# A change to a kernel

A Trainium2 kernel in raw Bass. Each change is traced through the code before it is run; then its result is given, and at the end why.

## The inputs

From the reference program:

~~~python
kernel_name = 'mk_xattn_ffn_d1_seqx_r8_70d7e3'
~~~

The reference program's inputs, by name, type and shape:

~~~text
x: float32 [128, 64, 128]
ctx_1024: float32 [128, 64, 128]
L0_xattn_W_diff: float32 [128, 128]
L0_xattn_b_diff: float32 [128]
L0_xattn_ln_g: float32 [128]
L0_xattn_ln_b: float32 [128]
L0_xattn_W1: float32 [512, 128]
L0_xattn_b1: float32 [512]
L0_xattn_W2: float32 [128, 512]
L0_xattn_b2: float32 [128]
L0_ffn_weight: float32 [128, 128]
L0_ffn_bias: float32 [128]
~~~

## The kernel

This version passes the check below.

~~~python
from contextlib import ExitStack
import concourse.bass as bass
from concourse import mybir
F32 = mybir.dt.float32
F32R = mybir.dt.float32r
BF16 = mybir.dt.bfloat16
F16 = mybir.dt.float16
F8 = mybir.dt.float8e4
ALU = mybir.AluOpType
ACT = mybir.ActivationFunctionType
AX = mybir.AxisListType
P = 128
LN_EPS = 1e-5
PROB_EPS = 1e-8
TANH_GAIN, TANH_SHIFT = 0.499, 0.5
E4M3FN_MAX = 448.0
E4M3_SAFE = 128.0
class Chunk:
    def __init__(self, half, odd, lag, chunks):
        self.n = 2 * half + (odd - lag)
        self.pair = half + (odd - lag) // 2
        self.buf = (odd - lag) % 2
        self.live = not isinstance(half, int) or 0 <= self.n < chunks
def wait(eng, sem, count):
    if isinstance(count, int) and count <= 0:
        return
    eng.wait_ge(sem, count)
def is_chunk(k, n):
    return isinstance(k.n, int) and k.n == n
def run_steps(eng, chunks, last_lag, step):
    first = (last_lag + 3) // 2
    for n in range(2 * first):
        step(lambda lag, n=n: Chunk(n // 2, n % 2, lag, chunks))
    with eng.Fori(first, chunks // 2) as half:
        for odd in range(2):
            step(lambda lag, odd=odd: Chunk(half, odd, lag, chunks))
    for n in range(chunks, chunks + last_lag):
        step(lambda lag, n=n: Chunk(n // 2, n % 2, lag, chunks))
def xattn_ffn_kernel(nc, x, ctx_in, W_diff, b_diff, ln_g, ln_b, W1, b1, W2, b2, Wf, bf, out):
    B, S, D = x.shape
    HID = W1.shape[0]
    HB = HID // P
    assert D == P and 2 * S == P
    T = B * S // P
    G = 4
    C = G * D
    NC = T // G
    EPW = 256
    x_d = x.rearrange("b s d -> (b s) d").rearrange("(c t p) d -> c p t d", t=G, p=P)
    ctx_d = ctx_in.rearrange("b s d -> (b s) d").rearrange("(c t p) d -> c p t d", t=G, p=P)
    out_d = out.rearrange("b s d -> (b s) d").rearrange("(c t p) d -> c p t d", t=G, p=P)
    with ExitStack() as ctx:
        def sb(name, shape, dt=F32):
            return ctx.enter_context(nc.sbuf_tensor(name, shape, dt))
        def sem(name):
            return ctx.enter_context(nc.semaphore(name))
        bank = [ctx.enter_context(nc.psum_tensor(f"bank{i}", [P, 512], F32)) for i in range(8)]
        X = sb("X", [P, T * D])
        TQK = sb("TQK", [P, 2 * T * D])
        TQ = TQK[:, 0:T * D]
        TK = TQK[:, T * D:2 * T * D]
        F = sb("F", [P, T * D])
        PV = sb("PV", [P, T * (D + 1)])
        SUM = sb("SUM", [P, 2 * T])
        SUMQ, SUMK = SUM[:, 0:T], SUM[:, T:2 * T]
        NORM = sb("NORM", [P, 2 * T])
        RNORM = sb("RNORM", [P, 2 * T])
        GAINQ = sb("GAINQ", [P, T])
        GAINK = sb("GAINK", [P, T])
        HALFK = sb("HALFK", [P, T])
        SHIFT = sb("SHIFT", [P, T])
        NRATIO = sb("NRATIO", [P, T])
        LRATIO = sb("LRATIO", [P, T])
        VARF = sb("VARF", [P, T])
        RSTDF = sb("RSTDF", [P, T])
        ident = sb("ident", [P, P])
        half_c = sb("half_c", [P, 1])
        pow_c = sb("pow_c", [P, 2 * G])
        eps_c = sb("eps_c", [P, 2 * G])
        WdT = sb("WdT", [P, D])
        W1h = sb("W1h", [P, HID], F32R)
        W1l = sb("W1l", [P, HID], F32R)
        b1c = sb("b1c", [P, HB])
        b1_raw = sb("b1_raw", [P, HB])
        W2T = sb("W2T", [P, HB * D])
        Wf_raw = sb("Wf_raw", [P, D])
        Wf8 = sb("Wf8", [P, D], F8)
        WfT = sb("WfT", [P, D], BF16)
        ident8 = sb("ident8", [P, P], F8)
        rows = sb("rows", [P, 5 * D])
        bd_r, b2_r, g_r, b_r, bf_r = (rows[:, i * D:(i + 1) * D] for i in range(5))
        row_mean = sb("row_mean", [P, 1])
        g_col = sb("g_col", [P, 1])
        b_col = sb("b_col", [P, 1])
        LN_c = sb("LN_c", [P, 4 * C])
        ctx_c = LN_c[:, 0:2 * C]
        q_c = sb("q_c", [P, 2 * C])
        vT_c = sb("vT_c", [P, 2 * C])
        diff_c, dT_c = q_c, vT_c
        lT_c = sb("lT_c", [P, 2 * C])
        E_c = sb("E_c", [P, 2 * C])
        hTh = sb("hTh", [P, 2 * C], F32R)
        hTl = sb("hTl", [P, 2 * C], F32R)
        xstat = sb("xstat", [P, 2 * G * 6])
        xmv = sb("xmv", [P, 2 * G * 2])
        xgap = sb("xgap", [P, 2 * G])
        xvar = sb("xvar", [P, 2 * G])
        xrstd = sb("xrstd", [P, 2 * G])
        nrden = sb("nrden", [P, 2 * G])
        sso = sb("sso", [P, 2 * G])
        ovar = sb("ovar", [P, 2 * G])
        orstd = sb("orstd", [P, 2 * G])
        hid_c = TQ[:, 0:2 * HB * C]
        h_c = q_c
        x1_c = vT_c
        xq_c = ctx_c[:, 0:C // 2].bitcast(F8)
        xqT_c = ctx_c[:, C:2 * C].bitcast(BF16)
        r16_c = LN_c[:, 2 * C:3 * C].bitcast(F16)
        Wd_raw = E_c[:, 0:D]
        W1_raw, W1u = LN_c[:, 2 * C:2 * C + HB * D], LN_c[:, 3 * C:3 * C + HID]
        W2_raw = lT_c[:, 0:HID]
        wq = [SUM[:, :], NORM[:, :], RNORM[:, :]]
        centre = E_c[:, D:2 * D]
        VT_B, P_B = (bank[0], bank[7]), (bank[1], bank[2])
        D_B, L_B, S_B, EP_B = bank[2], bank[3], (bank[4], bank[7]), ((bank[5], bank[6]), (bank[0], bank[1]))
        M1_B, M2_B, HT_B, XQ_B, FF_B = (bank[0], bank[1]), (bank[2], bank[3]), bank[4], bank[5], bank[6]
        def chunk(t, k, width=C):
            return t[:, bass.ds(k.n * width, width)] if not isinstance(k.n, int) else t[:, k.n * width:(k.n + 1) * width]
        def buf(t, k, width=C):
            return t[:, k.buf * width:(k.buf + 1) * width]
        def tile(t, k, i):
            return t[:, k.buf * C + i * D:k.buf * C + (i + 1) * D]
        def tanh_both(k):
            sides = TQK[:, :].rearrange("p (s c) -> p s c", s=2)
            at = k.n * C
            return sides[:, :, bass.ds(at, C)] if not isinstance(at, int) else sides[:, :, at:at + C]
        def ln_tile(side, k, i):
            at = (2 * k.buf + side) * C + i * D
            return LN_c[:, at:at + D]
        def tiles(ap):
            return ap.rearrange("p (t d) -> p t d", d=D)
        def per_tile(t, k, i=0, n=G):
            at = k.n * G + i
            return t[:, bass.ds(at, n)] if not isinstance(at, int) else t[:, at:at + n]
        def all_tile(t, k, i, width=D, stride=D):
            at = (k.n * G + i) * stride
            return t[:, bass.ds(at, width)] if not isinstance(at, int) else t[:, at:at + width]
        def over_tiles(row):
            return row.unsqueeze(1).broadcast_to([P, G, D])
        def over_features(col):
            return col.unsqueeze(2).broadcast_to([P, G, D])
        def pv_chunk(k):
            w = D + 1
            at = k.n * G * w
            ap = PV[:, bass.ds(at, G * w)] if not isinstance(at, int) else PV[:, at:at + G * w]
            return ap.rearrange("p (t w) -> p t w", w=w)[:, :, 0:D]
        wd_in, bd_in, bd_ready, rows_in, w_in, wf_in, consts = sem("wd_in"), sem("bd_in"), sem("bd_ready"), sem("rows_in"), sem("w_in"), sem("wf_in"), sem("consts")
        rows_ready, wd_ps, wd_sb, w_ps, w_sb = (
            sem("rows_ready"), sem("wd_ps"), sem("wd_sb"), sem("w_ps"), sem("w_sb"))
        b1_ps, w_done, wf_step, wf_q, wf_ps, wf_sb, fb_ready, e_zero = (
            sem("b1_ps"), sem("w_done"), sem("wf_step"), sem("wf_q"), sem("wf_ps"), sem("wf_sb"),
            sem("fb_ready"), sem("e_zero"))
        x_in = [sem(f"x_in{i}") for i in range(2)]
        ctx_sem = [sem(f"ctx_in{i}") for i in range(2)]
        x_bn, x_halves, x_terms = sem("x_bn"), sem("x_halves"), sem("x_terms")
        x_var, x_rstd, xb_ready = sem("x_var"), sem("x_rstd"), sem("xb_ready")
        q_ready, qb_ready, pq_ready = sem("q_ready"), sem("qb_ready"), sem("pq_ready")
        tanh_k, tanh_q = sem("tanh_k"), sem("tanh_q")
        vT_ps, vT_sb, P_ps, P_sb = sem("vT_ps"), sem("vT_sb"), sem("P_ps"), sem("P_sb")
        norms, lratio = sem("norms"), sem("lratio")
        kscaled = sem("kscaled")
        kpart, ln_ready, diff_ready, lr_ready = sem("kpart"), sem("ln_ready"), sem("diff_ready"), sem("lr_ready")
        dT_ps, dT_sb, lT_ps, lT_sb = sem("dT_ps"), sem("dT_sb"), sem("lT_ps"), sem("lT_sb")
        s_ps, e_ready, ep_ps, rden, f_ready = sem("s_ps"), sem("e_ready"), sem("ep_ps"), sem("rden"), sem("f_ready")
        fvar_ready = sem("fvar_ready")
        h_ready, hT_ps, hi_ready, lo_ready = sem("h_ready"), sem("hT_ps"), sem("hi_ready"), sem("lo_ready")
        m1_ps, gelu_ready, m2_ps, o_ready = sem("m1_ps"), sem("gelu_ready"), sem("m2_ps"), sem("o_ready")
        fln_ready, frstd, ovar_ready, oeps_ready, orstd_ready = (
            sem("fln_ready"), sem("frstd"), sem("ovar_ready"), sem("oeps_ready"), sem("orstd_ready"))
        xn_ready, x1_ready, x1_bn, x1_halves, x1_terms, x1_var, x1_rstd = (
            sem("xn_ready"), sem("x1_ready"), sem("x1_bn"), sem("x1_halves"), sem("x1_terms"), sem("x1_var"),
            sem("x1_rstd"))
        x1b_ready, xq_ready, xqT_ps, xqT_sb, ff_ps, r16_ready, y_ready = (
            sem("x1b_ready"), sem("xq_ready"), sem("xqT_ps"), sem("xqT_sb"), sem("ff_ps"), sem("r16_ready"),
            sem("y_ready"))
        stored = sem("stored")
        row_step = sem("row_step")
        feps_ready = sem("feps_ready")
        norm_step, halfk_ready, b1_ready = sem("norm_step"), sem("halfk_ready"), sem("b1_ready")
        CONSTS = 8
        EARLY = NC - 2
        block = ctx.enter_context(nc.Block())
        @block.sync
        def _(sp):
            def load(k):
                wait(sp, tanh_k, k.n - 1)
                wait(sp, vT_ps, k.n - 1)
                sp.dma_start(tiles(buf(ctx_c, k)), ctx_d[k.n]).then_inc(ctx_sem[k.buf], 16)
                wait(sp, x_var, k.n - 1)
                sp.dma_start(tiles(chunk(X, k)), x_d[k.n]).then_inc(x_in[k.buf], 16)
            for n in range(2):
                load(Chunk(0, n, 0, NC))
            sp.dma_start(W1_raw.rearrange("p (j d) -> p j d", d=D),
                         W1.rearrange("(j p) d -> p j d", p=P)).then_inc(w_in, 16)
            sp.dma_start(W2_raw, W2).then_inc(w_in, 16)
            sp.dma_start(g_col[:, :], ln_g.unsqueeze(1), allow_slow_non_contiguous=True).then_inc(w_in, 16)
            sp.dma_start(b_col[:, :], ln_b.unsqueeze(1), allow_slow_non_contiguous=True).then_inc(w_in, 16)
            sp.dma_start(b1_raw[:, :], b1.rearrange("(j p) -> p j", p=P),
                         allow_slow_non_contiguous=True).then_inc(w_in, 16)
            for n in range(2, 4):
                load(Chunk(n // 2, n % 2, 0, NC))
            for row, vec in ((b2_r, b2), (g_r, ln_g), (b_r, ln_b), (bf_r, bf)):
                sp.dma_start(row, vec.unsqueeze(0).broadcast_to([P, D])).then_inc(rows_in, 16)
            sp.dma_start(Wf_raw[:, :], Wf).then_inc(wf_in, 16)
            with sp.Fori(2, NC // 2) as half:
                for odd in range(2):
                    load(Chunk(half, odd, 0, NC))
            def store(k):
                wait(sp, y_ready, k.n + 1)
                sp.dma_start(out_d[k.n], tiles(chunk(F, k))).then_inc(stored, 16)
            with sp.Fori(0, NC // 2) as half:
                for odd in range(2):
                    store(Chunk(half, odd, 0, NC))
            sp.wait_ge(stored, 16 * NC)
        @block.gpsimd
        def _(pool):
            pool.memset(ident[:, :], 0.0).then_inc(consts, 1)
            pool.wait_ge(consts, 1)
            pool.affine_select(out=ident[:, :], in_=ident[:, :], compare_op=ALU.not_equal, fill=1.0,
                               base=0, pattern=[[-1, P]], channel_multiplier=1).then_inc(consts, 1)
            pool.memset(pow_c[:, :], -0.5).then_inc(consts, 1)
            pool.wait_ge(consts, 3)
            pool.tensor_scalar(centre, ident[:, :], -1.0 / D, None, ALU.add).then_inc(consts, 1)
            pool.memset(eps_c[:, :], LN_EPS).then_inc(consts, 1)
            pool.tensor_copy(ident8[:, :], ident[:, :], saturate=False).then_inc(consts, 1)
            pool.memset(half_c[:, :], TANH_SHIFT).then_inc(consts, 1)
            pool.memset(PV[:, :].rearrange("p (t w) -> p t w", w=D + 1)[:, :, D:D + 1], -1.0).then_inc(consts, 1)
            def phase1(at):
                k = at(0)
                if k.live:
                    pool.wait_ge(x_var, k.n + 1)
                    wait(pool, q_ready, k.n - 1)
                    pool.tensor_tensor(buf(xrstd, k, G), buf(xvar, k, G), pow_c[:, 0:G], ALU.pow).then_inc(x_rstd, 1)
                k = at(1)
                if k.live:
                    pool.wait_ge(q_ready, k.n + 1)
                    pool.tensor_tensor(tiles(chunk(F, k)), tiles(buf(q_c, k)), over_tiles(bd_r),
                                       ALU.add).then_inc(qb_ready, 1)
                if is_chunk(k, 2):
                    pool.wait_ge(w_ps, 1)
                    pool.memset(E_c[:, :], 0.0).then_inc(e_zero, 1)
            pool.wait_ge(bd_ready, 1)
            run_steps(pool, NC, 1, phase1)
            def phase2(at):
                k = at(0)
                if k.live:
                    wait(pool, dT_ps, k.n - 1)
                    if is_chunk(k, 1):
                        pool.wait_ge(tanh_q, NC)
                        pool.wait_ge(norms, 2)
                    pool.tensor_tensor(tiles(buf(diff_c, k)), tiles(chunk(TK, k)),
                                       over_features(per_tile(GAINK, k)), ALU.mult).then_inc(kscaled, 1)
                    pool.wait_ge(kscaled, k.n + 1)
                    pool.tensor_tensor(tiles(buf(diff_c, k)), tiles(buf(diff_c, k)),
                                       over_features(per_tile(SHIFT, k)), ALU.add).then_inc(kpart, 1)
                k = at(2)
                if k.live:
                    pool.tensor_tensor(tiles(chunk(X, k)), tiles(chunk(X, k)), over_tiles(b_r),
                                       ALU.add).then_inc(xb_ready, 1)
            pool.wait_ge(norms, 1)
            pool.wait_ge(qb_ready, NC)
            pool.wait_ge(tanh_q, NC - 1)
            run_steps(pool, NC, 2, phase2)
            n = [0]
            def link(ins):
                n[0] += 1
                ins.then_inc(wf_step, 1)
                pool.wait_ge(wf_step, n[0])
            pool.wait_ge(wf_in, 16)
            link(pool.tensor_scalar(wq[0], Wf_raw[:, :], E4M3FN_MAX, -E4M3FN_MAX, ALU.min, ALU.max))
            link(pool.tensor_scalar(wq[1], wq[0], E4M3_SAFE, -E4M3_SAFE, ALU.min, ALU.max))
            link(pool.tensor_copy(Wf8[:, :], wq[1], saturate=False))
            link(pool.tensor_copy(wq[1], Wf8[:, :]))
            link(pool.tensor_scalar(wq[2], wq[0], 0.5, None, ALU.mult))
            link(pool.tensor_copy(Wf8[:, :], wq[2], saturate=False))
            link(pool.tensor_copy(wq[2], Wf8[:, :]))
            link(pool.tensor_scalar(wq[2], wq[2], 2.0, None, ALU.mult))
            link(pool.tensor_tensor(wq[0], wq[0], wq[0], ALU.mult))
            link(pool.tensor_scalar(wq[0], wq[0], E4M3_SAFE * E4M3_SAFE, None, ALU.is_gt))
            link(pool.tensor_tensor(wq[2], wq[2], wq[1], ALU.subtract))
            link(pool.tensor_tensor(wq[2], wq[2], wq[0], ALU.mult))
            pool.tensor_tensor(wq[1], wq[1], wq[2], ALU.add).then_inc(wf_q, 1)
            def phase3(at):
                k = at(4)
                if k.live:
                    pool.wait_ge(x1_ready, k.n + 1)
                    pool.tensor_tensor(tiles(chunk(F, k)), tiles(buf(x1_c, k)), over_tiles(bf_r),
                                       ALU.add).then_inc(x1b_ready, 1)
                k = at(2)
                if k.live:
                    pool.wait_ge(ovar_ready, k.n + 1)
                    wait(pool, xn_ready, k.n - 1)
                    pool.tensor_tensor(buf(ovar, k, G), buf(sso, k, G), eps_c[:, 0:G], ALU.add).then_inc(oeps_ready, 1)
                    pool.wait_ge(oeps_ready, k.n + 1)
                    pool.tensor_tensor(buf(orstd, k, G), buf(ovar, k, G), pow_c[:, 0:G], ALU.pow).then_inc(orstd_ready, 1)
                k = at(6)
                if k.live:
                    pool.wait_ge(r16_ready, k.n + 1)
                    pool.wait_ge(x1b_ready, k.n + 1)
                    pool.tensor_tensor(chunk(F, k), buf(r16_c, k), chunk(F, k), ALU.add).then_inc(y_ready, 1)
                k = at(0)
                if k.live:
                    pool.wait_ge(h_ready, k.n + 1)
                    pool.tensor_tensor(tiles(chunk(F, k)), tiles(chunk(F, k)), over_tiles(b2_r),
                                       ALU.add).then_inc(fb_ready, 1)
                k = at(3)
                if k.live:
                    pool.wait_ge(x1_var, k.n + 1)
                    wait(pool, xq_ready, k.n - 1)
                    pool.tensor_tensor(buf(xrstd, k, G), buf(xvar, k, G), pow_c[:, 0:G], ALU.pow).then_inc(x1_rstd, 1)
            late = slice(EARLY * G, NC * G)
            pool.wait_ge(fvar_ready, NC)
            pool.tensor_tensor(VARF[:, late], VARF[:, late], eps_c[:, :], ALU.add).then_inc(feps_ready, 1)
            pool.wait_ge(feps_ready, 1)
            pool.tensor_tensor(RSTDF[:, late], VARF[:, late], pow_c[:, :], ALU.pow).then_inc(frstd, 1)
            pool.wait_ge(rows_ready, 1)
            run_steps(pool, NC, 6, phase3)
        @block.scalar
        def _(act):
            act.dma_start(Wd_raw, W_diff).then_inc(wd_in, 16)
            act.dma_start(bd_r, b_diff.unsqueeze(0).broadcast_to([P, D])).then_inc(bd_in, 16)
            act.wait_ge(wd_ps, 1)
            act.activation(WdT[:, :], bank[6][:, 0:D], ACT.Copy).then_inc(wd_sb, 1)
            def phase1(at):
                k = at(0)
                if k.live:
                    act.wait_ge(ctx_sem[k.buf], 16 * (k.pair + 1))
                    for i in range(G):
                        last = act.activation(all_tile(TK, k, i), tile(ctx_c, k, i), ACT.Tanh,
                                              accum_out=per_tile(SUMK, k, i, 1))
                    last.then_inc(tanh_k, 1)
                    act.wait_ge(vT_ps, k.n + 1)
                    wait(act, P_ps, k.n - 1)
                    act.activation(buf(vT_c, k), VT_B[k.buf][:, :], ACT.Copy).then_inc(vT_sb, 1)
                k = at(1)
                if k.live:
                    act.wait_ge(P_ps, k.n + 1)
                    if is_chunk(k, 0):
                        act.wait_ge(consts, CONSTS)
                    act.activation(pv_chunk(k), tiles(P_B[k.buf][:, :]), ACT.Copy).then_inc(P_sb, 1)
                k = at(2)
                if k.live:
                    act.wait_ge(q_ready, k.n + 1)
                    for i in range(G):
                        last = act.activation(all_tile(TQ, k, i), tile(q_c, k, i), ACT.Tanh,
                                              accum_out=per_tile(SUMQ, k, i, 1))
                    last.then_inc(tanh_q, 1)
                if is_chunk(k, 0):
                    act.wait_ge(w_ps, 1)
                    act.wait_ge(w_in, 16 * 5)
                    act.activation(W1u, bank[3][:, :], ACT.Copy)
                    act.activation(W1h[:, :], bank[3][:, :], ACT.Identity, scale=g_col[:, 0:1])
                    act.activation(W2T[:, :], bank[4][:, :], ACT.Copy).then_inc(w_sb, 1)
            run_steps(act, NC, 2, phase1)
            act.preload_act_table_set("natural_log_exp_and_others")
            def upper_half(h):
                act.wait_ge(hT_ps, h.n + 1)
                wait(act, m1_ps, HB * (h.n - 1))
                act.activation(buf(hTh, h), HT_B[:, :], ACT.Copy).then_inc(hi_ready, 1)
            def phase2(at):
                k = at(0)
                if k.live:
                    wait(act, lr_ready, k.n - 1)
                    wait(act, lT_ps, k.n - 1)
                    act.activation(LN_c[:, k.buf * 2 * C:(k.buf + 1) * 2 * C].rearrange("p (s c) -> p s c", s=2),
                                   tanh_both(k), ACT.Ln, bias=half_c[:, 0:1], scale=TANH_GAIN).then_inc(ln_ready, 1)
                if is_chunk(k, 0):
                    act.wait_ge(norms, 2)
                    act.activation(LRATIO[:, :], NRATIO[:, :], ACT.Ln).then_inc(lratio, 1)
                k = at(2)
                if k.live:
                    act.wait_ge(s_ps, k.n + 1)
                    wait(act, ep_ps, k.n - 1)
                    for h in range(2):
                        rows_h = slice(h * S, (h + 1) * S)
                        last = act.activation(tiles(buf(E_c, k))[rows_h, :, rows_h],
                                              tiles(S_B[k.buf][:, :])[rows_h, :, rows_h],
                                              ACT.Exp, scale=-float(D) ** -0.5)
                    last.then_inc(e_ready, 1)
                if is_chunk(k, NC - 1):
                    act.preload_act_table_set("gelu_and_others")
                k = at(1)
                if k.live:
                    wait(act, s_ps, k.n - 1)
                    act.wait_ge(dT_ps, k.n + 1)
                    act.activation(buf(dT_c, k), D_B[:, :], ACT.Copy).then_inc(dT_sb, 1)
                    act.wait_ge(lT_ps, k.n + 1)
                    act.activation(buf(lT_c, k), L_B[:, :], ACT.Copy).then_inc(lT_sb, 1)
                k = at(3)
                if is_chunk(k, NC - 2):
                    upper_half(Chunk(0, 0, 0, NC))
                if k.live:
                    act.wait_ge(f_ready, k.n + 1)
                    for i in range(G):
                        last = act.activation(all_tile(TK, k, i), all_tile(F, k, i), ACT.Square,
                                              scale=float(D) ** -0.5, accum_out=per_tile(VARF, k, i, 1))
                    last.then_inc(fvar_ready, 1)
                if is_chunk(k, EARLY - 1):
                    cols = slice(0, EARLY * G)
                    act.wait_ge(fvar_ready, EARLY)
                    act.activation(VARF[:, cols], VARF[:, cols], ACT.Ln, bias=eps_c[:, 0:1]).then_inc(fln_ready, 1)
                    act.wait_ge(fln_ready, 1)
                    act.activation(RSTDF[:, cols], VARF[:, cols], ACT.Exp, scale=-0.5).then_inc(frstd, 1)
            act.wait_ge(w_done, 1)
            act.wait_ge(b1_ready, 1)
            act.wait_ge(e_zero, 1)
            run_steps(act, NC, 3, phase2)
            def phase3(at):
                h, m, o, q = at(0), at(1), at(2), at(5)
                def gelu(j):
                    if m.live:
                        act.wait_ge(m1_ps, HB * m.n + (j + 1))
                        if j == 0:
                            wait(act, m2_ps, m.n - 1)
                        act.activation(buf(hid_c, m, HB * C)[:, j * C:(j + 1) * C], M1_B[j % 2][:, :], ACT.Gelu,
                                       bias=b1c[:, j:j + 1]).then_inc(gelu_ready, 1)
                gelu(0)
                gelu(1)
                if is_chunk(m, 0):
                    act.wait_ge(wf_ps, 1)
                    act.activation(WfT[:, :], bank[7][:, 0:D], ACT.Copy).then_inc(wf_sb, 1)
                if h.live and not is_chunk(h, 0):
                    upper_half(h)
                if o.live:
                    act.wait_ge(o_ready, o.n + 1)
                    wait(act, oeps_ready, o.n - 1)
                    for i in range(G):
                        last = act.activation(all_tile(TK, o, i), all_tile(F, o, i), ACT.Square,
                                              scale=float(D) ** -0.5,
                                              accum_out=sso[:, o.buf * G + i:o.buf * G + i + 1])
                    last.then_inc(ovar_ready, 1)
                gelu(2)
                gelu(3)
                if q.live:
                    act.wait_ge(xqT_ps, q.n + 1)
                    wait(act, ff_ps, q.n - 1)
                    act.activation(buf(xqT_c, q), XQ_B[:, :], ACT.Copy).then_inc(xqT_sb, 1)
                    act.wait_ge(ff_ps, q.n + 1)
                    wait(act, y_ready, q.n - 1)
                    act.activation(buf(r16_c, q), FF_B[:, :], ACT.Copy).then_inc(r16_ready, 1)
            run_steps(act, NC, 5, phase3)
        @block.vector
        def _(dve):
            def centre_row(row, steps_before):
                n = steps_before
                dve.tensor_reduce(row_mean[:, :], row, AX.X, ALU.add).then_inc(row_step, 1)
                dve.wait_ge(row_step, n + 1)
                dve.tensor_scalar(row_mean[:, :], row_mean[:, :], 1.0 / D, None, ALU.mult).then_inc(row_step, 1)
                dve.wait_ge(row_step, n + 2)
                return dve.tensor_scalar(row, row, row_mean[:, :], None, ALU.subtract)
            dve.wait_ge(bd_in, 16)
            centre_row(bd_r, 0).then_inc(bd_ready, 1)
            def stats_terms(k, taken, halves):
                st = xstat[:, k.buf * G * 6:(k.buf + 1) * G * 6].rearrange("p (t s) -> p t s", s=6)
                mv = xmv[:, k.buf * G * 2:(k.buf + 1) * G * 2].rearrange("p (t s) -> p t s", s=2)
                gap = buf(xgap, k, G)
                dve.wait_ge(taken, k.n + 1)
                dve.tensor_tensor(mv, st[:, :, 1:3], st[:, :, 4:6], ALU.add)
                dve.tensor_tensor(gap, st[:, :, 1], st[:, :, 4], ALU.subtract).then_inc(halves, 1)
            def stats_halves(k, halves, terms):
                mv = xmv[:, k.buf * G * 2:(k.buf + 1) * G * 2].rearrange("p (t s) -> p t s", s=2)
                gap = buf(xgap, k, G)
                dve.wait_ge(halves, k.n + 1)
                dve.scalar_tensor_tensor(out=gap, in0=gap, scalar=0.25, in1=gap, op0=ALU.mult, op1=ALU.mult)
                dve.tensor_scalar(mv[:, :, 1], mv[:, :, 1], 1.0 / D, LN_EPS, ALU.mult, ALU.add)
                dve.tensor_scalar(mv[:, :, 0], mv[:, :, 0], 0.5, None, ALU.mult).then_inc(terms, 1)
            def stats_var(k, terms, done):
                mv = xmv[:, k.buf * G * 2:(k.buf + 1) * G * 2].rearrange("p (t s) -> p t s", s=2)
                dve.wait_ge(terms, k.n + 1)
                dve.tensor_tensor(buf(xvar, k, G), buf(xgap, k, G), mv[:, :, 1], ALU.add).then_inc(done, 1)
            def take_norms(first, end, part):
                cols, n = slice(first * G, end * G), 2 * part
                sums, norm, rnorm = (t[:, :].rearrange("p (s t) -> p s t", s=2)[:, :, cols] for t in (SUM, NORM, RNORM))
                dve.wait_ge(tanh_k, end)
                dve.wait_ge(tanh_q, end)
                dve.tensor_scalar(norm, sums, TANH_GAIN, TANH_SHIFT * D + PROB_EPS,
                                  ALU.mult, ALU.add).then_inc(norm_step, 1)
                dve.wait_ge(norm_step, n + 1)
                dve.reciprocal(rnorm, norm).then_inc(norm_step, 1)
                dve.wait_ge(norm_step, n + 2)
                dve.tensor_scalar(HALFK[:, cols], rnorm[:, 1], TANH_SHIFT, None, ALU.mult).then_inc(halfk_ready, 1)
                dve.tensor_scalar(GAINK[:, cols], rnorm[:, 1], -TANH_GAIN, None, ALU.mult)
                dve.tensor_scalar(GAINQ[:, cols], rnorm[:, 0], TANH_GAIN, None, ALU.mult)
                dve.tensor_tensor(NRATIO[:, cols], norm[:, 1], rnorm[:, 0], ALU.mult)
                dve.wait_ge(halfk_ready, part + 1)
                dve.scalar_tensor_tensor(out=SHIFT[:, cols], in0=rnorm[:, 0], scalar=TANH_SHIFT, in1=HALFK[:, cols],
                                         op0=ALU.mult, op1=ALU.subtract).then_inc(norms, 1)
                dve.wait_ge(norms, part + 1)
            def phase1(at):
                s, q, r = at(0), at(1), at(3)
                if s.live:
                    dve.wait_ge(x_in[s.buf], 16 * (s.pair + 1))
                    for i in range(G):
                        last = dve.bn_stats(xstat[:, (s.buf * G + i) * 6:(s.buf * G + i + 1) * 6], all_tile(X, s, i))
                    last.then_inc(x_bn, 1)
                if r.live:
                    dve.wait_ge(qb_ready, r.n + 1)
                    dve.wait_ge(P_sb, r.n + 1)
                    dve.tensor_tensor(tiles(chunk(F, r)), tiles(chunk(F, r)), pv_chunk(r), ALU.add).then_inc(pq_ready, 1)
                if is_chunk(q, NC - 1):
                    dve.wait_ge(w_sb, 1)
                    dve.scalar_tensor_tensor(out=W1l[:, :], in0=bank[3][:, :], scalar=g_col[:, 0:1],
                                             in1=W1h[:, :].bitcast(F32), op0=ALU.mult,
                                             op1=ALU.subtract).then_inc(w_done, 1)
                if s.live:
                    wait(dve, q_ready, s.n - 1)
                    stats_terms(s, x_bn, x_halves)
                    stats_halves(s, x_halves, x_terms)
                    stats_var(s, x_terms, x_var)
                if q.live:
                    dve.wait_ge(x_rstd, q.n + 1)
                    wait(dve, tanh_q, q.n - 1)
                    wait(dve, qb_ready, q.n - 1)
                    for i in range(G):
                        m = (q.buf * G + i) * 2
                        last = dve.tensor_scalar(tile(q_c, q, i), all_tile(X, q, i), xmv[:, m:m + 1],
                                                 xrstd[:, q.buf * G + i:q.buf * G + i + 1], ALU.subtract, ALU.mult)
                    last.then_inc(q_ready, 1)
                if is_chunk(r, EARLY - 1):
                    take_norms(0, EARLY, 0)
                    dve.wait_ge(b1_ps, 1)
                    dve.tensor_tensor(b1c[:, :], bank[5][:, 0:HB], b1_raw[:, :], ALU.add).then_inc(b1_ready, 1)
            run_steps(dve, NC, 3, phase1)
            take_norms(EARLY, NC, 1)
            def take_h(h):
                wait(dve, hT_ps, h.n - 1)
                dve.tensor_tensor(tiles(buf(h_c, h)), tiles(chunk(F, h)), over_features(per_tile(RSTDF, h)),
                                  ALU.mult).then_inc(h_ready, 1)
            def phase2(at):
                k = at(0)
                if k.live:
                    dve.wait_ge(kpart, k.n + 1)
                    for i in range(G):
                        last = dve.scalar_tensor_tensor(out=tile(diff_c, k, i), in0=all_tile(TQ, k, i),
                                                        scalar=per_tile(GAINQ, k, i, 1),
                                                        in1=tile(diff_c, k, i), op0=ALU.mult, op1=ALU.add)
                    last.then_inc(diff_ready, 1)
                    dve.wait_ge(ln_ready, k.n + 1)
                    if is_chunk(k, 0):
                        dve.wait_ge(lratio, 1)
                    for i in range(G):
                        last = dve.scalar_tensor_tensor(out=ln_tile(1, k, i), in0=ln_tile(0, k, i),
                                                        scalar=per_tile(LRATIO, k, i, 1), in1=ln_tile(1, k, i),
                                                        op0=ALU.add, op1=ALU.subtract)
                    last.then_inc(lr_ready, 1)
                k = at(2)
                if k.live:
                    dve.wait_ge(ep_ps, k.n + 1)
                    for hb in range(2):
                        o = k.buf * G + 2 * hb
                        last = dve.reciprocal(nrden[:, o:o + 2],
                                              EP_B[k.buf][hb][:, :].rearrange("p (t w) -> p t w", w=EPW)[:, :, D])
                    last.then_inc(rden, 1)
                    dve.wait_ge(rden, k.n + 1)
                    for i in range(G):
                        ep = EP_B[k.buf][i // 2][:, (i % 2) * EPW:(i % 2) * EPW + D]
                        last = dve.scalar_tensor_tensor(out=all_tile(F, k, i), in0=ep,
                                                        scalar=nrden[:, k.buf * G + i:k.buf * G + i + 1],
                                                        in1=all_tile(F, k, i), op0=ALU.mult, op1=ALU.add)
                    last.then_inc(f_ready, 1)
                if is_chunk(k, NC - 2):
                    dve.wait_ge(frstd, 1)
                    take_h(Chunk(0, 0, 0, NC))
                    dve.wait_ge(rows_in, 16 * 4)
                    centre_row(b2_r, 2).then_inc(rows_ready, 1)
            dve.wait_ge(pq_ready, NC)
            run_steps(dve, NC, 2, phase2)
            def output(o):
                if o.live:
                    dve.wait_ge(m2_ps, o.n + 1)
                    dve.wait_ge(fb_ready, o.n + 1)
                    dve.tensor_tensor(chunk(F, o), M2_B[o.buf][:, :], chunk(F, o), ALU.add).then_inc(o_ready, 1)
            def residual(x1):
                if x1.live:
                    dve.wait_ge(orstd_ready, x1.n + 1)
                    for i in range(G):
                        last = dve.scalar_tensor_tensor(out=all_tile(F, x1, i), in0=all_tile(F, x1, i),
                                                        scalar=orstd[:, x1.buf * G + i:x1.buf * G + i + 1],
                                                        in1=g_r, op0=ALU.mult, op1=ALU.mult)
                    last.then_inc(xn_ready, 1)
                    dve.wait_ge(xn_ready, x1.n + 1)
                    wait(dve, x1b_ready, x1.n - 1)
                    wait(dve, xq_ready, x1.n - 1)
                    dve.tensor_tensor(buf(x1_c, x1), chunk(X, x1), chunk(F, x1), ALU.add).then_inc(x1_ready, 1)
            def phase3(at):
                h, mlp, o, x1, q = at(0), at(1), at(2), at(3), at(4)
                if is_chunk(h, 2):
                    dve.wait_ge(frstd, 2)
                if h.live and not is_chunk(h, 0):
                    take_h(h)
                if mlp.live:
                    output(o)
                    residual(x1)
                else:
                    residual(x1)
                    output(o)
                if q.live:
                    wait(dve, xqT_ps, q.n - 1)
                    dve.wait_ge(x1_rstd, q.n + 1)
                if x1.live:
                    dve.wait_ge(x1_ready, x1.n + 1)
                    for i in range(G):
                        at_i = x1.buf * G + i
                        last = dve.bn_stats(xstat[:, at_i * 6:at_i * 6 + 6], tile(x1_c, x1, i))
                    last.then_inc(x1_bn, 1)
                if q.live:
                    for i in range(G):
                        m = (q.buf * G + i) * 2
                        last = dve.tensor_scalar(tile(xq_c, q, i), tile(x1_c, q, i), xmv[:, m:m + 1],
                                                 xrstd[:, q.buf * G + i:q.buf * G + i + 1],
                                                 ALU.subtract, ALU.mult, saturate=False)
                    last.then_inc(xq_ready, 1)
                if x1.live:
                    wait(dve, x1_rstd, x1.n - 1)
                    stats_terms(x1, x1_bn, x1_halves)
                if h.live:
                    dve.wait_ge(hi_ready, h.n + 1)
                    dve.tensor_tensor(buf(hTl, h), HT_B[:, :], buf(hTh, h).bitcast(F32),
                                      ALU.subtract).then_inc(lo_ready, 1)
                if x1.live:
                    stats_halves(x1, x1_halves, x1_terms)
                    stats_var(x1, x1_terms, x1_var)
            dve.wait_ge(xb_ready, NC)
            run_steps(dve, NC, 4, phase3)
        @block.tensor
        def _(pe):
            pe.wait_ge(consts, CONSTS)
            pe.wait_ge(wd_in, 16)
            pe.matmul(bank[6][:, 0:D], Wd_raw, centre, start=True, stop=True).then_inc(wd_ps, 1)
            def phase1(at):
                k = at(0)
                if k.live:
                    pe.wait_ge(ctx_sem[k.buf], 16 * (k.pair + 1))
                    wait(pe, vT_sb, k.n - 1)
                    for i in range(G):
                        last = pe.transpose(VT_B[k.buf][:, i * D:(i + 1) * D], tile(ctx_c, k, i), ident[:, :])
                    last.then_inc(vT_ps, 1)
                k = at(1)
                if k.live:
                    if is_chunk(k, 0):
                        pe.wait_ge(wd_sb, 1)
                    pe.wait_ge(vT_sb, k.n + 1)
                    wait(pe, P_sb, k.n - 1)
                    for i in range(G):
                        last = pe.matmul(P_B[k.buf][:, i * D:(i + 1) * D], tile(vT_c, k, i), WdT[:, :],
                                         start=True, stop=True)
                    last.then_inc(P_ps, 1)
                if is_chunk(k, 1):
                    pe.wait_ge(w_in, 16 * 5)
                    for j in range(HB):
                        pe.transpose(bank[3][:, j * D:(j + 1) * D], W1_raw[:, j * D:(j + 1) * D], ident[:, :])
                        last = pe.matmul(bank[4][:, j * D:(j + 1) * D], W2_raw[:, j * D:(j + 1) * D], centre,
                                         start=True, stop=True)
                    last.then_inc(w_ps, 1)
            run_steps(pe, NC, 1, phase1)
            pe.wait_ge(w_sb, 1)
            for j in range(HB):
                last = pe.matmul(bank[5][:, j:j + 1], W1u[:, j * D:(j + 1) * D], b_col[:, :], start=True, stop=True)
            last.then_inc(b1_ps, 1)
            def phase2(at):
                k = at(2)
                if k.live:
                    pe.wait_ge(e_ready, k.n + 1)
                    wait(pe, f_ready, k.n - 1)
                    for i in range(G):
                        o = (i % 2) * EPW
                        last = pe.matmul(EP_B[k.buf][i // 2][:, o:o + D + 1], tile(E_c, k, i),
                                         all_tile(PV, k, i, D + 1, D + 1), start=True, stop=True)
                    last.then_inc(ep_ps, 1)
                k = at(1)
                if k.live:
                    pe.wait_ge(dT_sb, k.n + 1)
                    pe.wait_ge(lT_sb, k.n + 1)
                    wait(pe, e_ready, k.n - 1)
                    for i in range(G):
                        last = pe.matmul(S_B[k.buf][:, i * D:(i + 1) * D], tile(lT_c, k, i), tile(dT_c, k, i),
                                         start=True, stop=True)
                    last.then_inc(s_ps, 1)
                k = at(0)
                if k.live:
                    pe.wait_ge(diff_ready, k.n + 1)
                    wait(pe, dT_sb, k.n)
                    for i in range(G):
                        last = pe.transpose(D_B[:, i * D:(i + 1) * D], tile(diff_c, k, i), ident[:, :])
                    last.then_inc(dT_ps, 1)
                    pe.wait_ge(lr_ready, k.n + 1)
                    wait(pe, lT_sb, k.n)
                    for i in range(G):
                        last = pe.transpose(L_B[:, i * D:(i + 1) * D], ln_tile(1, k, i), ident[:, :])
                    last.then_inc(lT_ps, 1)
            pe.wait_ge(P_sb, NC)
            pe.wait_ge(w_done, 1)
            run_steps(pe, NC, 2, phase2)
            def phase3(at):
                h, m, q = at(0), at(1), at(5)
                def mlp1(j):
                    if m.live:
                        if is_chunk(m, 0) and j == 0:
                            pe.wait_ge(f_ready, NC)
                        if j == 0:
                            pe.wait_ge(hi_ready, m.n + 1)
                            pe.wait_ge(lo_ready, m.n + 1)
                        wait(pe, gelu_ready, HB * m.n + (j - 1))
                        ps = M1_B[j % 2][:, :]
                        w_hi, w_lo = W1h[:, j * P:(j + 1) * P], W1l[:, j * P:(j + 1) * P]
                        pe.matmul(ps, w_hi, buf(hTh, m), start=True, stop=False)
                        pe.matmul(ps, w_hi, buf(hTl, m), start=False, stop=False)
                        pe.matmul(ps, w_lo, buf(hTh, m), start=False, stop=True).then_inc(m1_ps, 1)
                def mlp2(j):
                    if m.live:
                        if j == 0:
                            wait(pe, o_ready, m.n - 1)
                        pe.wait_ge(gelu_ready, HB * m.n + (j + 1))
                        for i in range(G):
                            last = pe.matmul(M2_B[m.buf][:, i * D:(i + 1) * D],
                                             buf(hid_c, m, HB * C)[:, j * C + i * D:j * C + (i + 1) * D],
                                             W2T[:, j * D:(j + 1) * D], start=(j == 0 and i == 0), stop=(j == HB - 1),
                                             skip_group_check=True)
                        if j == HB - 1:
                            last.then_inc(m2_ps, 1)
                mlp1(0)
                mlp1(1)
                if is_chunk(m, 0):
                    pe.wait_ge(wf_q, 1)
                    pe.transpose(bank[7][:, 0:D], wq[1], ident[:, :]).then_inc(wf_ps, 1)
                if q.live:
                    pe.wait_ge(xq_ready, q.n + 1)
                    wait(pe, xqT_sb, q.n)
                if h.live:
                    pe.wait_ge(h_ready, h.n + 1)
                    wait(pe, lo_ready, h.n)
                    wait(pe, hi_ready, h.n)
                    for i in range(G):
                        last = pe.transpose(HT_B[:, i * D:(i + 1) * D], tile(h_c, h, i), ident[:, :])
                    last.then_inc(hT_ps, 1)
                if q.live:
                    for i in range(G):
                        last = pe.matmul(XQ_B[:, i * D:(i + 1) * D], tile(xq_c, q, i), ident8[:, :],
                                         start=True, stop=True)
                    last.then_inc(xqT_ps, 1)
                mlp2(0)
                mlp1(2)
                mlp2(1)
                mlp1(3)
                mlp2(2)
                mlp2(3)
                if q.live:
                    if is_chunk(q, 0):
                        pe.wait_ge(wf_sb, 1)
                    pe.wait_ge(xqT_sb, q.n + 1)
                    wait(pe, r16_ready, q.n)
                    for i in range(G):
                        last = pe.matmul(FF_B[:, i * D:(i + 1) * D], tile(xqT_c, q, i), WfT[:, :],
                                         start=True, stop=True)
                    last.then_inc(ff_ps, 1)
            pe.wait_ge(e_ready, NC)
            run_steps(pe, NC, 5, phase3)
_INS = ['x', 'ctx_1024', 'L0_xattn_W_diff', 'L0_xattn_b_diff', 'L0_xattn_ln_g', 'L0_xattn_ln_b', 'L0_xattn_W1',
        'L0_xattn_b1', 'L0_xattn_W2', 'L0_xattn_b2', 'L0_ffn_weight', 'L0_ffn_bias']
def kernel(**inputs):
    import numpy as _np
    import concourse.bacc as _bacc
    from concourse import mybir as _mybir
    from concourse.bass_utils import run_bass_kernel_spmd as _run
    nc = _bacc.Bacc("TRN2", target_bir_lowering=False, num_devices=1)
    arrays, args = {}, []
    for name in _INS:
        a = _np.ascontiguousarray(inputs[name])
        arrays[f"in_{name}_dram"] = a
        args.append(nc.dram_tensor(f"in_{name}_dram", a.shape, _mybir.dt.from_np(a.dtype), kind="ExternalInput").ap())
    shape = arrays["in_x_dram"].shape
    args.append(nc.dram_tensor("out_0_dram", shape, _mybir.dt.float32, kind="ExternalOutput").ap())
    xattn_ffn_kernel(nc, *args)
    r = _run(nc, [arrays], core_ids=[0])
    return r.results[0]["out_0_dram"]
~~~

## The check

Each version is built for the chip and then run in the instruction-level simulator with its race detector on. The run must end, and the outputs must be finite and agree with the reference within bounds. A version can fail by a data race, a semaphore race, a deadlock, NaN or inf, wrong values, a read of memory that it has not written, or a refusal by the build. The simulator fills memory that was never written with NaN and refuses most reads of bytes that still belong to an earlier tile. The race detector takes semaphore waits and drains, with what follows from them, as order. Queue order serves between TensorE's matmuls and transposes, except in the row-tile case below; on another engine it does not order a compute instruction's write after an earlier compute instruction's read, whatever the distance. It also counts as data races, when nothing orders them, two engines on one PSUM bank and 32-partition quadrant, reads included; two matmuls from different row tiles of one tiling mode into one bank and quadrant; and two Pool instructions in which different Q7 cores both read or both write the same 16 partitions, the cores being counted from each operand's start partition. A wait on an engine's compute instruction covers its earlier compute instructions. Most reads of SBUF or PSUM bytes last written under another tensor's name are refused, padding included.

## Change 1, to the kernel above

~~~diff
--- before.py
+++ after.py
@@ -185,7 +185,7 @@
             sem("y_ready"))
         stored = sem("stored")
         row_step = sem("row_step")
-        feps_ready = sem("feps_ready")
+        feps_ready, lT_last_sb = sem("feps_ready"), sem("lT_last_sb")
         norm_step, halfk_ready, b1_ready = sem("norm_step"), sem("halfk_ready"), sem("b1_ready")
         CONSTS = 8
         EARLY = NC - 2
@@ -395,7 +395,7 @@
                     act.wait_ge(dT_ps, k.n + 1)
                     act.activation(buf(dT_c, k), D_B[:, :], ACT.Copy).then_inc(dT_sb, 1)
                     act.wait_ge(lT_ps, k.n + 1)
-                    act.activation(buf(lT_c, k), L_B[:, :], ACT.Copy).then_inc(lT_sb, 1)
+                    act.activation(buf(lT_c, k)[:, 0:C - D], L_B[:, 0:C - D], ACT.Copy).then_inc(lT_sb, 1)
                 k = at(3)
                 if is_chunk(k, NC - 2):
                     upper_half(Chunk(0, 0, 0, NC))
@@ -537,6 +537,11 @@
                 dve.tensor_tensor(tiles(buf(h_c, h)), tiles(chunk(F, h)), over_features(per_tile(RSTDF, h)),
                                   ALU.mult).then_inc(h_ready, 1)
             def phase2(at):
+                k = at(1)
+                if k.live:
+                    wait(dve, s_ps, k.n - 1)
+                    dve.wait_ge(lT_ps, k.n + 1)
+                    dve.tensor_copy(tile(lT_c, k, G - 1), L_B[:, (G - 1) * D:C]).then_inc(lT_last_sb, 1)
                 k = at(0)
                 if k.live:
                     dve.wait_ge(kpart, k.n + 1)
@@ -681,6 +686,7 @@
                 if k.live:
                     pe.wait_ge(dT_sb, k.n + 1)
                     pe.wait_ge(lT_sb, k.n + 1)
+                    pe.wait_ge(lT_last_sb, k.n + 1)
                     wait(pe, e_ready, k.n - 1)
                     for i in range(G):
                         last = pe.matmul(S_B[k.buf][:, i * D:(i + 1) * D], tile(lT_c, k, i), tile(dT_c, k, i),
@@ -695,6 +701,7 @@
                     last.then_inc(dT_ps, 1)
                     pe.wait_ge(lr_ready, k.n + 1)
                     wait(pe, lT_sb, k.n)
+                    wait(pe, lT_last_sb, k.n)
                     for i in range(G):
                         last = pe.transpose(L_B[:, i * D:(i + 1) * D], ln_tile(1, k, i), ident[:, :])
                     last.then_inc(lT_ps, 1)
~~~

### Trace

1. The diff, hunk by hunk.
- Hunk 1 adds the semaphore `lT_last_sb`.
- Hunk 2 narrows the ScalarE copy out of `L_B` (`bank[3]`) to columns `0:C - D` = 0:384 of `buf(lT_c, k)`; it still increments `lT_sb`.
- Hunk 3 adds a VectorE `tensor_copy` at lag 1 in phase 2: `L_B[:, 384:512]` into `tile(lT_c, k, 3)`, behind waits on `s_ps` and `lT_ps`, incrementing `lT_last_sb`.
- Hunk 4 makes the score matmuls into `S_B` wait for `lT_last_sb >= k.n + 1`.
- Hunk 5 makes the transposes into `L_B` wait for `lT_last_sb >= k.n`.

2. Shapes and operands. With D = 128, G = 4, C = 512, `L_B` is `[128, 512]` fp32, one 2 KiB bank on all 128 partitions. ScalarE reads bytes 0 to 1535 of each partition, VectorE bytes 1536 to 2047. `tile(lT_c, k, 3)` starts at `k.buf * 512 + 384`, width 128, matching the source. One PSUM input and an SBUF fp32 output are legal on VectorE. The two copies together fill all 512 columns, written first by the four `pe.transpose(L_B[:, i * D:(i + 1) * D], ...)`.

3. Counts. VectorE runs `run_steps(dve, NC, 2, phase2)`: `first` = 2, steps 0 to 3 unrolled, the loop to NC - 1, then steps NC and NC + 1. Lag 1 is dead at step 0 (n = -1), live from step 1 (n = 0) to step NC (n = NC - 1), dead at NC + 1. So `lT_last_sb` reaches NC, and the highest TensorE wait is NC. One engine increments it, in chunk order.

4. Can the new waits close a cycle? VectorE step s needs `lT_ps >= s` (chunk s - 1 transposed) and `s_ps >= s - 2`. TensorE transposes chunk s - 1 in its step s - 1, after `lr_ready >= s` from VectorE step s - 1 and `lT_last_sb >= s - 1` from the head of VectorE step s - 1. Earlier in that TensorE step, the lag 1 matmuls need `lT_last_sb >= s - 1`, the same increment, and the lag 2 matmuls need `f_ready >= s - 4`, from VectorE step s - 3. For s = 1: `lT_ps >= 1` needs `lr_ready >= 1` only, and the `s_ps` wait is dropped. For s = 5: `lT_ps >= 5` comes from TensorE step 4, which needs VectorE step 4. ScalarE step s raises `ln_ready` to s + 1 behind `lT_ps >= s - 1`, also earlier. Every chain from VectorE step s leads back to an earlier VectorE step, so the run can end.

5. Reuse of `lT_c`. Buffer `k.buf` was last read by the matmuls of chunk n - 2, whose last one brings `s_ps` to n - 1; `wait(dve, s_ps, k.n - 1)` covers it. For n = 0, `lT_c[:, 0:512]` held `W2_raw`, read by matmuls before `w_ps`. Those precede the transposes on the TensorE queue, and `dve.wait_ge(lT_ps, 1)` covers that engine's earlier instructions. The alias shares the tensor name.

6. Reuse of `L_B` by TensorE. Chunk n's transposes wait for `lT_sb >= n` and `lT_last_sb >= n`, so both readers of chunk n - 1 are complete. The earlier VectorE read of `bank[3]` for `W1l` is behind `pe.wait_ge(w_done, 1)`. In phase 3 `M2_B[1]` is `bank[3]`; the last copy is covered by the TensorE wait `lT_last_sb >= NC` before the last score matmuls.

7. Are the two readers of `bank[3]` ordered against each other? For chunk 0, ScalarE step 1 runs `act.wait_ge(lT_ps, k.n + 1)` and then its copy. VectorE step 1 runs `dve.wait_ge(lT_ps, k.n + 1)` and then its copy. Both are released by `lT_ps` = 1. VectorE has no wait on `lT_sb`, and ScalarE none on `lT_last_sb`. Indirect order: before its copy VectorE last waited on `kpart >= 1`, `ln_ready >= 1` and `lratio >= 1`; the ScalarE increments come from its step 0, ahead of its copy. Before its copy ScalarE waited on `dT_ps >= 1` and `lT_ps >= 1`, raised in TensorE step 0, where the wait on `lT_last_sb` has count 0 and is dropped. A middle chunk, n = 5: TensorE's transposes waited `lT_sb >= 5` and `lT_last_sb >= 5`, which cover chunk 4's copies only. Chunk NC - 1 is alike. The Trainium skill, "PSUM — Partial Sum Buffer", states that two engines on one bank and quadrant collide, a ScalarE read with a VectorE read included, even on disjoint columns. Both copies span all four quadrants of `bank[3]`, unordered for every chunk.

8. Weighing. Shapes, counts, buffer reuse and TensorE ordering hold, and no deadlock arises. The one fault is the pair of unordered reads of `bank[3]` by ScalarE and VectorE, which the check counts as a data race. It does not depend on schedule and is first met at chunk 0 of phase 2. The forecast is a failure by a PSUM bank conflict.

Verdict before the run: it fails with a data race (chance of passing: 3 in 100).

### Result

The version failed with a data race.

~~~text
PsumBankConflict: PSUM bank conflict (core 0): Activation READ(bank3) and the earlier DVE READ(bank3) both use PSUM bank 3, partitions 0-31, and nothing orders them: the earlier instruction is DVE instruction #268 and engine Activation is only synchronized with DVE instructions through #267.
Prior Instruction I-2003 : DVE TensorCopy wait:S[lT_ps]>=1 out=[dt.float32@lT_c_set+384:[[1024, 128], [1, 128]]] in=[dt.float32@bank3_set+384:[[512, 128], [1, 128]]]  update:S[lT_last_sb]++1
Current Instruction I-929 : ACT Activation wait:S[lT_ps]>=1 out=[dt.float32@lT_c_set:[[1024, 128], [1, 384]]] in=[dt.float32@bank3_set:[[512, 128], [1, 384]], 0, 1, 0] func=ActivationFunctionType.Copy  update:S[lT_sb]++1
~~~

## Trying a fix

Step 7 found this fault. The message's DVE TensorCopy I-2003 (#268) and Activation I-929 both read bank 3 behind `lT_ps` >= 1 alone, and Activation's knowledge of DVE stops at #267. The repair must order the pair: VectorE also waits for `lT_sb`.

~~~diff
--- before.py
+++ after.py
@@ -542,4 +542,5 @@
                     wait(dve, s_ps, k.n - 1)
                     dve.wait_ge(lT_ps, k.n + 1)
+                    dve.wait_ge(lT_sb, k.n + 1)
                     dve.tensor_copy(tile(lT_c, k, G - 1), L_B[:, (G - 1) * D:C]).then_inc(lT_last_sb, 1)
                 k = at(0)
~~~

The ScalarE copy of a chunk now ends before the VectorE copy, and TensorE's wait on `lT_last_sb` holds the next chunk's transposes and so the next ScalarE copy. The new risk is a cycle: VectorE step s needs the ScalarE lag 1 copy of step s, which needs `s_ps` >= s - 1 and `dT_ps` >= s from TensorE step s - 1, fed by VectorE step s - 1. No cycle appears, so a pass is likely. Chance of passing: 95 in 100.

The patched version passed the check.

The pass confirms that a `lT_sb` wait before the VectorE copy removes the bank conflict, and that this wait and the change's own close no cycle in the simulated run; the patched version was not run on a chip. The patch cures the fault and keeps the split. It gives up the overlap of the two copies of a chunk. The `lT_ps` wait kept just above is implied by the new one. The code shows no other place to mend.

## Why change 1 failed

The deciding rule is that of the Trainium skill, "PSUM — Partial Sum Buffer": two engines may not use one bank and 32-partition quadrant at once, reads and disjoint columns included. Before the change ScalarE was the only reader of `L_B` in phase 2, ordered against TensorE by `lT_ps` and `wait(pe, lT_sb, k.n)`.

A chip would be harmed where the copies overlap in time: that page reports a collision error, status 1004, and mostly wrong data for colliding readers; this kernel on a chip is not run.

The trace in hindsight. Step 7 decided it, and holds. Step 4's deepest count holds too: "the lag 2 matmuls need `f_ready >= s - 4`, from VectorE step s - 3". In TensorE step s - 1 the lag 2 chunk is s - 3, so the wait is `f_ready >= s - 4`; that is chunk s - 5's increment, made in VectorE step s - 3 at lag 2. One word of step 4 is false: for s = 1, `lT_ps >= 1` does not need `lr_ready >= 1` only. On the TensorE queue those transposes also stand behind other waits, `diff_ready >= 1` from VectorE step 0 among them; these too come from earlier work, so the finding stands. The failing run stopped at chunk 0. The patched version keeps every wait of the change, adds one, and ran to its end, which bears out the finding of no deadlock. That the later chunks conflict without the new wait rests on the code, not on a run.

To carry over. When the evacuation of one PSUM bank is split by columns between ScalarE and VectorE, check that the two reads are ordered against each other, by a semaphore wait between the readers or by waits through another engine. A shared wait on the producing TensorE instruction releases both together, and accesses to one bank and quadrant that overlap in time collide even on disjoint columns.
